# A change to a kernel

A Trainium2 kernel in Tile for eight cores. Each change is traced through the code before it is run; then its result is given, and at the end why.

## The inputs

From the reference program:

~~~python
kernel_name = 'mk_seq_preln_d1_jaxref_r2_0fa339'
~~~

The reference program's inputs, by name, type and shape, before any split over the cores:

~~~text
L0_attn_x: bfloat16 [2, 4096, 512]
L0_attn_ln_gamma: bfloat16 [512]
L0_attn_ln_beta: bfloat16 [512]
L0_attn_W_in: bfloat16 [2048, 512]
L0_attn_conv_w: bfloat16 [1024, 1, 4]
L0_attn_conv_b: bfloat16 [1024]
L0_attn_A_log: bfloat16 [1024, 16]
L0_attn_D_param: bfloat16 [1024]
L0_attn_W_xproj: bfloat16 [33, 1024]
L0_attn_W_dt: bfloat16 [1024, 33]
L0_attn_b_dt: bfloat16 [1024]
L0_attn_W_out: bfloat16 [512, 1024]
L0_ffn_cond: bfloat16 [4, 2048, 256]
L0_ffn_mask: bfloat16 [4, 2048]
L0_ffn_W_shared: bfloat16 [512, 512]
L0_ffn_W_expert: bfloat16 [512, 512]
L0_ffn_W_gate: bfloat16 [512, 7]
L0_ffn_bias: bfloat16 [512]
~~~

## The kernel

This version passes the check below.

~~~python
from concourse import mybir
import concourse.bass as bass
DT = mybir.dt
ALU = mybir.AluOpType
ACTF = mybir.ActivationFunctionType
AX = mybir.AxisListType
BF = DT.bfloat16
FP = DT.float32
T = 512
NCH = 8
NS = 16
EPS = 1e-5
CH4 = ("core_b", "hbm")
def input_shard_spec():
    return {
        "L0_attn_conv_w": (CH4, None, None),
        "L0_attn_conv_b": (CH4,),
        "L0_attn_A_log": (CH4, None),
        "L0_attn_D_param": (CH4,),
        "L0_attn_W_dt": (CH4, None),
        "L0_attn_b_dt": (CH4,),
        "L0_attn_W_xproj": (None, CH4),
        "L0_attn_W_out": (None, CH4),
    }
def kernel(tc, ins, outs):
    nc = tc.nc
    V, S, G, PE = nc.vector, nc.scalar, nc.gpsimd, nc.tensor
    x_in = ins["L0_attn_x"]
    out = outs[0]
    pid = nc.partition_id()
    b = pid // 4
    q = pid % 4
    xgd = [nc.dram_tensor(f"xgd{c}", [8, 128, 512], BF) for c in range(NCH)]
    cd = [nc.dram_tensor(f"cd{c}", [NS, T], BF) for c in range(NCH)]
    og = [nc.dram_tensor(f"og{c}", [8, 128, 512], BF) for c in range(NCH)]
    import contextlib
    with contextlib.ExitStack() as es:
        cp = es.enter_context(tc.tile_pool(name="const", bufs=1))
        pers = es.enter_context(tc.tile_pool(name="pers", bufs=1))
        wk = es.enter_context(tc.tile_pool(name="wk", bufs=2))
        sm = es.enter_context(tc.tile_pool(name="sm", bufs=4))
        ap_ = es.enter_context(tc.tile_pool(name="ap", bufs=7))
        gp = es.enter_context(tc.tile_pool(name="gp", bufs=3))
        psw = es.enter_context(tc.psum_pool(name="psw", bufs=3))
        psy = es.enter_context(tc.psum_pool(name="psy", bufs=2))
        psm = es.enter_context(tc.psum_pool(name="psm", bufs=3))
        rvd = [nc.dram_tensor(f"rvd{c}", [128, 8, 256], BF) for c in range(NCH)]
        recv = rvd
        g0 = [pers.tile([128, T], BF, name="g0B"), pers.tile([128, T], BF, name="g0C"), pers.tile([8, T], BF, name="g0D")]
        xpd = [nc.dram_tensor(f"xpd{c}", [8, 33, T], BF) for c in range(NCH)]
        idf = cp.tile([128, 128], FP, name="idf")
        ident = cp.tile([128, 128], BF, name="ident")
        G.memset(idf[:], 1.0)
        G.affine_select(out=idf[:], in_=idf[:], pattern=[[-1, 128]], compare_op=ALU.is_equal,
                        fill=0.0, base=0, channel_multiplier=1)
        V.tensor_copy(out=ident[:], in_=idf[:])
        dmat = cp.tile([128, 129], BF, name="dmat")
        V.memset(dmat[:], 0.0)
        V.tensor_copy(out=dmat[:, 1:129], in_=idf[:])
        V.tensor_sub(out=dmat[:, 0:128], in0=dmat[:, 0:128], in1=ident[:])
        drep = cp.tile([128, 129, NS], BF, name="drep")
        V.tensor_copy(out=drep[:], in_=dmat[:].unsqueeze(2).to_broadcast([128, 129, NS]))
        mhalf = cp.tile([128, 4], FP, name="mhalf")
        V.memset(mhalf[:], -0.5)
        ones1 = cp.tile([1, 128], BF, name="ones1")
        V.memset(ones1[:], 1.0)
        def load(shape, src, name, eng=None, dt=BF):
            t = cp.tile(shape, dt, name=name)
            (eng or nc.sync).dma_start(out=t[:], in_=src)
            return t
        def x_own_tile(t, tok):
            nc.sync.dma_start(out=t, in_=x_in[bass.ds(b, 1), tok, :].rearrange("o p f -> (o p) f"))
        def ln_tiles(xts, res, slow):
            n = len(xts)
            mv = sm.tile([128, 4, 2], FP, name="mv")
            for i, xt in enumerate(xts):
                st = sm.tile([128, 6], FP, name="bst")
                V.bn_stats(out=st[:], in_=xt[:])
                V.bn_aggr(out=mv[:, i, :], in_=st[:])
            vv = sm.tile([128, 4], FP, name="vv")
            V.tensor_scalar(out=vv[:, 0:n], in0=mv[:, 0:n, 1], scalar1=1.0 + EPS, scalar2=EPS * EPS,
                            op0=ALU.mult, op1=ALU.add)
            rs = sm.tile([128, 4], FP, name="rs")
            G.tensor_tensor(out=rs[:, 0:n], in0=vv[:, 0:n], in1=mhalf[:, 0:n], op=ALU.pow)
            for _ in range(slow):
                yield
            for i, xt in enumerate(xts):
                xn = wk.tile([128, 512], BF, name="xn")
                V.tensor_scalar(out=xn[:], in0=xt[:], scalar1=mv[:, i, 0:1], scalar2=rs[:, i:i + 1],
                                op0=ALU.subtract, op1=ALU.mult)
                tp = psm.tile([128, 4, 128], BF, name="tp", tag="mm")
                for k in range(4):
                    PE.transpose(out=tp[:, k, :], in_=xn[:, k * 128:(k + 1) * 128], identity=ident[:])
                if slow:
                    yield
                S.copy(res[i], tp[:].rearrange("p a b -> p (a b)"))
        def x_chunk(c):
            t = [wk.tile([128, 512], BF, name="x0", tag="xt", bufs=4) for j in range(4)]
            for j in range(4):
                x_own_tile(t[j][:], slice(c * T + j * 128, c * T + (j + 1) * 128))
            return t
        x0 = x_chunk(0)
        win = wk.tile([128, 4, 512], BF, name="win", tag="wnat", bufs=1)
        W_in = ins["L0_attn_W_in"]
        nc.scalar.dma_start(out=win[:, 0:2, :], in_=W_in[bass.ds(q * 256, 256), :].rearrange("(m p) k -> p m k", p=128))
        nc.scalar.dma_start(out=win[:, 2:4, :], in_=W_in[bass.ds(q * 256 + 1024, 256), :].rearrange("(m p) k -> p m k", p=128))
        gam = load([128, 4], ins["L0_attn_ln_gamma"][:].rearrange("(k p) -> p k", p=128), "gam")
        bet = load([128, 4], ins["L0_attn_ln_beta"][:].rearrange("(k p) -> p k", p=128), "bet")
        cw = load([128, 2, 4], ins["L0_attn_conv_w"][:].rearrange("(m p) o k -> p m (o k)", p=128), "cw")
        cb = load([128, 2], ins["L0_attn_conv_b"][:].rearrange("(m p) -> p m", p=128), "cb")
        al = load([128, 2, NS], ins["L0_attn_A_log"][:].rearrange("(m p) n -> p m n", p=128), "al")
        dp = load([128, 2], ins["L0_attn_D_param"][:].rearrange("(m p) -> p m", p=128), "dp")
        wdt = load([128, 2, 33], ins["L0_attn_W_dt"][:].rearrange("(m p) k -> p m k", p=128), "wdt")
        bdt = load([128, 2], ins["L0_attn_b_dt"][:].rearrange("(m p) -> p m", p=128), "bdt")
        wxp = load([33, 256], ins["L0_attn_W_xproj"][:], "wxp")
        wout = load([128, 4, 256], ins["L0_attn_W_out"][:].rearrange("(j p) d -> p j d", p=128), "wout")
        wg = load([128, 4, 7], ins["L0_ffn_W_gate"][:].rearrange("(k p) e -> p k e", p=128), "wg")
        fb = load([1, 512], ins["L0_ffn_bias"][:].rearrange("(o f) -> o f", o=1), "fb")
        def f32(src, shape, name):
            t = cp.tile(shape, FP, name=name)
            V.tensor_copy(out=t[:], in_=src)
            return t
        gamf = f32(gam[:], [128, 4], "gamf")
        cbf = f32(cb[:], [128, 2], "cbf")
        cwf = f32(cw[:], [128, 2, 4], "cwf")
        dpf = f32(dp[:], [128, 2], "dpf")
        bdtf = f32(bdt[:], [128, 2], "bdtf")
        A = cp.tile([128, 2, NS], FP, name="A")
        S.activation(A[:], al[:], ACTF.Exp)
        V.tensor_scalar(out=A[:], in0=A[:], scalar1=-1.0, scalar2=None, op0=ALU.mult)
        Ab = cp.tile([128, 2, NS], FP, name="Ab")
        V.tensor_scalar(out=Ab[:], in0=A[:], scalar1=0.001, scalar2=None, op0=ALU.mult)
        iA = cp.tile([128, 2, NS], FP, name="iA")
        V.tensor_scalar(out=iA[:], in0=A[:], scalar1=1e-8, scalar2=None, op0=ALU.add)
        V.reciprocal(out=iA[:], in_=iA[:])
        iAb = cp.tile([128, 2, NS], BF, name="iAb")
        V.tensor_copy(out=iAb[:], in_=iA[:])
        iAr = cp.tile([128, 2, NS], FP, name="iAr")
        V.tensor_copy(out=iAr[:], in_=iAb[:])
        wt = cp.tile([128, 4, 4, 128], BF, name="wt")
        biasx = cp.tile([128, 4], FP, name="biasx")
        bps = psm.tile([128, 4], FP, name="bps", tag="mm")
        for k in range(4):
            tp = psm.tile([128, 4, 128], BF, name="tp", tag="mm")
            for m in range(4):
                PE.transpose(out=tp[:, m, :], in_=win[:, m, k * 128:(k + 1) * 128], identity=ident[:])
            wraw = wk.tile([128, 4, 128], BF, name="wraw", bufs=1)
            S.copy(wraw[:], tp[:])
            V.tensor_scalar(out=wt[:, k, :, :], in0=wraw[:], scalar1=gamf[:, k:k + 1], scalar2=None, op0=ALU.mult)
            for m in range(4):
                PE.matmul(bps[:, m:m + 1], lhsT=wraw[:, m, :], rhs=bet[:, k:k + 1], start=(k == 0 and m == 0),
                          stop=(k == 3 and m == 3), skip_group_check=True)
        V.tensor_copy(out=biasx[:], in_=bps[:])
        cdg = cp.tile([128, 2, 4, 128], BF, name="cdg")
        idg = cp.tile([128, 2, NS, 128], BF, name="idg")
        for m in range(2):
            for k in range(4):
                V.tensor_scalar(out=cdg[:, m, k, :], in0=ident[:], scalar1=cwf[:, m, k:k + 1], scalar2=None, op0=ALU.mult)
        wxT = cp.tile([128, 2, 33], BF, name="wxT")
        tp = psm.tile([128, 2, 34], BF, name="tpx", tag="mm")
        for m in range(2):
            PE.transpose(out=tp[:, m, 0:33], in_=wxp[:, m * 128:(m + 1) * 128], identity=ident[0:33, 0:33])
        V.tensor_copy(out=wxT[:], in_=tp[:, :, 0:33])
        selF = cp.tile([128, NS], FP, name="selF")
        V.tensor_reduce(out=selF[:], in_=idf[:].rearrange("p (r n) -> p n r", n=NS), axis=AX.X, op=ALU.add)
        bp2 = cp.tile([128, 2], FP, name="bp2")
        V.tensor_reduce(out=bp2[:], in_=idf[:].rearrange("p (h r) -> p h r", h=2), axis=AX.X, op=ALU.add)
        b82 = cp.tile([8, 2], FP, name="b82")
        V.tensor_reduce(out=b82[:], in_=idf[0:8, 0:8].rearrange("p (h r) -> p h r", h=2), axis=AX.X, op=ALU.add)
        pm = cp.tile([128, 1], FP, name="pm")
        V.tensor_copy(out=pm[:], in_=bp2[:, bass.ds(b, 1)])
        pm8 = cp.tile([8, 1], FP, name="pm8")
        V.tensor_copy(out=pm8[:], in_=b82[:, bass.ds(b, 1)])
        sel = cp.tile([128, NS], BF, name="sel")
        V.tensor_scalar(out=sel[:], in0=selF[:], scalar1=pm[:, 0:1], scalar2=None, op0=ALU.mult)
        wdB = cp.tile([128, 2, 128], BF, name="wdB")
        wdC = cp.tile([128, 2, 128], BF, name="wdC")
        wd0 = cp.tile([8, 2, 128], BF, name="wd0")
        for m in range(2):
            for o, dst in ((1, wdB), (17, wdC)):
                rep = wk.tile([128, 8, NS], BF, name="rep", bufs=1)
                V.tensor_copy(out=rep[:], in_=wdt[:, m, o:o + NS].unsqueeze(1).to_broadcast([128, 8, NS]))
                tp = psm.tile([128, 128], BF, name="tpw", tag="mm")
                PE.transpose(out=tp[:], in_=rep[:].rearrange("p r n -> p (r n)"), identity=ident[:])
                V.tensor_scalar(out=dst[:, m, :], in0=tp[:], scalar1=pm[:, 0:1], scalar2=None, op0=ALU.mult)
            rep0 = wk.tile([128, 8], BF, name="rep0")
            V.tensor_copy(out=rep0[:], in_=wdt[:, m, 0:1].to_broadcast([128, 8]))
            tp = psm.tile([8, 128], BF, name="tpw0", tag="mm")
            PE.transpose(out=tp[:], in_=rep0[:], identity=ident[:])
            V.tensor_scalar(out=wd0[:, m, :], in0=tp[:], scalar1=pm8[:, 0:1], scalar2=None, op0=ALU.mult)
        iAT = cp.tile([NS, 2, 128], BF, name="iAT")
        for m in range(2):
            tp = psm.tile([NS, 128], BF, name="tpi", tag="mm")
            PE.transpose(out=tp[:], in_=iAb[:, m, :], identity=ident[:])
            V.tensor_copy(out=iAT[:, m, :], in_=tp[:])
        woT = cp.tile([128, 2, 512], BF, name="woT")
        wsT = cp.tile([128, 4, 512], BF, name="wsT")
        weT = cp.tile([128, 4, 512], BF, name="weT")
        carry = [cp.tile([128, NS], BF, name=f"carry{m}") for m in range(2)]
        def late_weights():
            for m in range(2):
                for n in range(NS):
                    V.tensor_scalar(out=idg[:, m, n, :], in0=ident[:], scalar1=iAr[:, m, n:n + 1], scalar2=None, op0=ALU.mult)
        def ffn_weights():
            for m in range(2):
                tp = psm.tile([128, 4, 128], BF, name="tp", tag="mm")
                for j in range(4):
                    PE.transpose(out=tp[:, j, :], in_=wout[:, j, m * 128:(m + 1) * 128], identity=ident[:])
                S.copy(woT[:, m, :], tp[:].rearrange("p a b -> p (a b)"))
                yield
            for nm, dst in (("L0_ffn_W_shared", wsT), ("L0_ffn_W_expert", weT)):
                src = wk.tile([128, 4, 512], BF, name="wffn", tag="wnat", bufs=1)
                nc.sync.dma_start(out=src[:], in_=ins[nm][:].rearrange("(j p) k -> p j k", p=128))
                for k in range(4):
                    tp = psm.tile([128, 4, 128], BF, name="tp", tag="mm")
                    for j in range(4):
                        PE.transpose(out=tp[:, j, :], in_=src[:, j, k * 128:(k + 1) * 128], identity=ident[:])
                    S.copy(dst[:, k, :], tp[:].rearrange("p a b -> p (a b)"))
                    yield
        cc = es.enter_context(tc.collective(
            replica_groups=[list(range(8))],
            shared_outs=[t[:] for t in recv + g0 + xgd[1:] + xpd[1:] + og], sems=4 * NCH))
        sems = cc.sems
        st = [dict() for _ in range(NCH)]
        def fe0(c):
            d = st[c]
            xt = wk.tile([128, 512], BF, name="xt", tag="xt", bufs=4)
            nc.sync.dma_start(out=xt[:], in_=x_in[bass.ds(b, 1), bass.ds(q * 128 + c * T, 128), :].rearrange("o p f -> (o p) f"))
            yield
            snd = wk.tile([128, 512], BF, name="xsnd", bufs=1)
            yield from ln_tiles([xt], [snd[:]], 6)
            n = cc.remote_dma_broadcast_einops(xgd[c][:], snd[:], remote_sem=sems[4 * c], repeat="R p f -> S R p f")
            cc.wait_inc(sems[4 * c], n, acquire=[xgd[c][:]])
            xnT = wk.tile([128, 4, 4, 128], BF, name="xnT", bufs=2)
            nc.sync.dma_start(out=xnT[:].rearrange("p j k t -> p j (k t)"),
                              in_=xgd[c][bass.ds(b * 4, 4)].rearrange("j p f -> p j f"))
            d["xnT"] = xnT
            yield
        def in_proj_x(c):
            d = st[c]
            xnT = d["xnT"]
            xpre = wk.tile([128, 2, T + 3], BF, name="xpre", bufs=2)
            d["xpre"] = xpre
            if c == 0:
                V.memset(xpre[:, :, 0:3], 0.0)
            else:
                S.copy(xpre[:, :, 0:3], st[c - 1]["xpre"][:, :, T:T + 3])
            for m in range(2):
                ps = psm.tile([128, T], FP, name="ps_in", tag="mm")
                for k in range(4):
                    PE.matmul(ps[:], lhsT=wt[:, k, m, :], rhs=xnT[:, :, k, :], start=(k == 0), stop=(k == 3))
                yield
                S.activation(xpre[:, m, 3:T + 3], ps[:], ACTF.Identity, bias=biasx[:, m:m + 1])
            yield
        def act_group(c1, c2):
            jobs = []
            fins = []
            if c1 is not None:
                d1 = st[c1]
                dtt = wk.tile([128, 2, T], FP, name="dtt")
                d1["dt"] = dtt
                gB, gC, gD = d1["g"]
                def mk_dt(m):
                    def pe():
                        ps = psm.tile([128, T], FP, name="ps_dt", tag="mm")
                        PE.matmul(ps[:], lhsT=wdB[:, m, :], rhs=gB[:], start=True, stop=False)
                        PE.matmul(ps[:], lhsT=wdC[:, m, :], rhs=gC[:], start=False, stop=False)
                        PE.matmul(ps[:], lhsT=wd0[:, m, :], rhs=gD[:], start=False, stop=True)
                        return ps
                    def act(ps):
                        S.activation(dtt[:, m, :], ps[:], ACTF.Softplus, bias=bdtf[:, m:m + 1])
                    return pe, act
                def fin():
                    V.tensor_scalar(out=dtt[:], in0=dtt[:], scalar1=0.001, scalar2=None, op0=ALU.add)
                fins.append(fin)
                jobs += [mk_dt(0), mk_dt(1)]
            if c2 is not None:
                d2 = st[c2]
                xs = wk.tile([128, 2, T], BF, name="xs", bufs=3)
                zs = wk.tile([128, 2, T], BF, name="zs", bufs=4)
                d2["xs"], d2["zs"] = xs, zs
                def mk_cv(m):
                    def pe():
                        ps = psm.tile([128, T], FP, name="ps_cv", tag="mm")
                        for k in range(4):
                            PE.matmul(ps[:], lhsT=cdg[:, m, k, :], rhs=d2["xpre"][:, m, k:k + T], start=(k == 0), stop=(k == 3))
                        return ps
                    def act(ps):
                        S.activation(xs[:, m, :], ps[:], ACTF.Silu, bias=cbf[:, m:m + 1])
                    return pe, act
                def mk_z(m):
                    def pe():
                        ps = psm.tile([128, T], FP, name="ps_z", tag="mm")
                        for k in range(4):
                            PE.matmul(ps[:], lhsT=wt[:, k, 2 + m, :], rhs=d2["xnT"][:, :, k, :], start=(k == 0), stop=(k == 3))
                        return ps
                    def act(ps):
                        S.activation(zs[:, m, :], ps[:], ACTF.Silu, bias=biasx[:, 2 + m:3 + m])
                    return pe, act
                jobs += [mk_cv(0), mk_cv(1), mk_z(0), mk_z(1)]
            fl = []
            na = 0
            for i, (pe, act) in enumerate(jobs):
                fl.append(pe())
                if len(fl) - na == 3:
                    jobs[na][1](fl[na])
                    na += 1
                yield "hold" if na else None
            while na < len(jobs):
                jobs[na][1](fl[na])
                na += 1
            yield
            for f in fins:
                f()
        def xproj(c):
            d = st[c]
            xs = d["xs"]
            ps = psm.tile([33, T], FP, name="ps_xp", tag="mm")
            for m in range(2):
                PE.matmul(ps[:], lhsT=wxT[:, m, :], rhs=xs[:, m, :], start=(m == 0), stop=(m == 1))
            yield
            xpb = wk.tile([33, T], BF, name="xpb", bufs=1)
            S.copy(xpb[:], ps[:])
            sem = sems[4 * c + 1]
            if c == 0:
                d["g"] = g0
                n = 0
                for t, lo, hi in ((g0[0], 1, 17), (g0[1], 17, 33), (g0[2], 0, 1)):
                    n += cc.remote_dma_broadcast_einops(t[:], xpb[lo:hi, :], remote_sem=sem, repeat="R p f -> S (R p) f")
                cc.wait_inc(sem, n, acquire=[t[:] for t in g0])
            else:
                n = cc.remote_dma_broadcast_einops(xpd[c][:], xpb[:], remote_sem=sem, repeat="R p f -> S R p f")
                cc.wait_inc(sem, n, acquire=[xpd[c][:]])
                gb = wk.tile([128, T], BF, name="gb")
                gc = wk.tile([128, T], BF, name="gc")
                gd = wk.tile([8, T], BF, name="gd")
                d["g"] = [gb, gc, gd]
                for r in range(8):
                    nc.sync.dma_start(out=gb[r * 16:r * 16 + 16, :], in_=xpd[c][r, 1:17, :])
                    nc.sync.dma_start(out=gc[r * 16:r * 16 + 16, :], in_=xpd[c][r, 17:33, :])
                nc.sync.dma_start(out=gd[:], in_=xpd[c][:, 0, :])
            yield
        def x_tr(c):
            d = st[c]
            xs = d["xs"]
            tp = psm.tile([128, 4, 2, 128], BF, name="tp_xT", tag="mm")
            for i in range(4):
                for m in range(2):
                    PE.transpose(out=tp[:, i, m, :], in_=xs[:, m, i * 128:(i + 1) * 128], identity=ident[:])
            yield
            xT = wk.tile([128, 4, 2, 128], BF, name="xT", bufs=3)
            S.copy(xT[:], tp[:])
            d["xT"] = xT
            yield
        def fe2(c):
            d = st[c]
            gB, gC, gD = d["g"]
            psc = psm.tile([NS, T], FP, name="ps_c", tag="mm")
            PE.matmul(psc[:], lhsT=sel[:], rhs=gC[:], start=True, stop=True)
            psb = psm.tile([128, 4, NS], FP, name="ps_bt", tag="mm")
            for i in range(4):
                PE.matmul(psb[:, i, :], lhsT=gB[:, i * 128:(i + 1) * 128], rhs=sel[:], start=True, stop=True,
                          skip_group_check=True)
            yield
            crow = wk.tile([NS, T], BF, name="crow", bufs=1)
            S.copy(crow[:], psc[:])
            nc.sync.dma_start(out=cd[c][:], in_=crow[:])
            bT = wk.tile([128, 4, NS], BF, name="bT")
            V.tensor_copy(out=bT[:], in_=psb[:])
            d["crow"] = crow
            yield
            bl = wk.tile([128, NS], BF, name="bl", bufs=3)
            V.tensor_tensor(out=bl[:], in0=drep[:, 128, :], in1=bT[:, 3, :], op=ALU.mult)
            d["bl"] = bl
            bd = wk.tile([128, 4, 129, NS], BF, name="bd")
            d["bd"] = bd
            for i in range(4):
                V.tensor_tensor(out=bd[:, i], in0=drep[:], in1=bT[:, i, :].unsqueeze(1).to_broadcast([128, 129, NS]), op=ALU.mult)
                yield
        def fe3(c):
            d = st[c]
            gB = d["g"][0]
            psb2 = psm.tile([NS, T], FP, name="ps_b", tag="mm")
            PE.matmul(psb2[:], lhsT=sel[:], rhs=gB[:], start=True, stop=True)
            yield
            crow = d["crow"]
            cbp = wk.tile([NS, T], BF, name="cbp", bufs=1)
            V.tensor_tensor(out=cbp[:], in0=psb2[:], in1=crow[:], op=ALU.mult)
            xg = wk.tile([128, 2, T], BF, name="xg")
            d["xg"] = xg
            yield
            for m in range(2):
                ps = psm.tile([128, T], FP, name="ps_g", tag="mm")
                PE.matmul(ps[:], lhsT=iAT[:, m, :], rhs=cbp[:], start=True, stop=True)
                yield
                V.scalar_tensor_tensor(out=xg[:, m, :], in0=ps[:], scalar=dpf[:, m:m + 1], in1=d["xs"][:, m, :],
                                       op0=ALU.add, op1=ALU.mult)
        def load_cbc(c, ng):
            t = wk.tile([128, 4, T], BF, name="cbc", bufs=3)
            nc.sync.dma_start(out=t[:].rearrange("p n t -> p (n t)"),
                              in_=cd[c][ng * 4:ng * 4 + 4, :].rearrange("n t -> (n t)").partition_broadcast(128))
            st[c].setdefault("cbc", {})[ng] = t
        SL = [(c, ng, m, k) for c in range(NCH) for ng in range(4) for m in range(2) for k in range(4)]
        NSL = len(SL)
        LA, LW, LAG = 6, 2, 8
        at, wps, gts, cgs = {}, {}, {}, {}
        def emit_a(s):
            c, ng, m, k = SL[s]
            n = ng * 4 + k
            a = ap_.tile([128, T], FP, name="a")
            S.activation(a[:], st[c]["dt"][:, m, :], ACTF.Exp, scale=A[:, m, n:n + 1])
            at[s] = a
        def emit_w(s):
            c, ng, m, k = SL[s]
            n = ng * 4 + k
            d = st[c]
            wp = psw.tile([128, T], FP, name="wp")
            for i in range(4):
                w = 129 if i < 3 else 128
                PE.matmul(wp[:, i * 128:i * 128 + w], lhsT=d["xT"][:, i, m, :], rhs=d["bd"][:, i, 0:w, n],
                          start=(i == 0), stop=(i == 3 and c == 0), skip_group_check=True)
            if c > 0:
                p = st[c - 1]
                PE.matmul(wp[:, 0:1], lhsT=p["xT"][:, 3, m, :], rhs=p["bl"][:, n:n + 1],
                          start=False, stop=True, skip_group_check=True)
            wps[s] = wp
        def emit_scan(s):
            c, ng, m, k = SL[s]
            n = ng * 4 + k
            g = s // 4
            if k == 0:
                gts[g] = gp.tile([128, 4, T], BF, name="gt")
            gt = gts[g]
            V.tensor_tensor_scan(out=gt[:, k, :], data0=wps.pop(s)[:], data1=at.pop(s)[:],
                                 initial=(0.0 if c == 0 else carry[m][:, n:n + 1]), op0=ALU.add, op1=ALU.mult)
            if k == 3:
                if c < NCH - 1:
                    G.tensor_copy(out=carry[m][:, ng * 4:ng * 4 + 4], in_=gt[:, :, T - 1])
                cg = gp.tile([128, 4, T], BF, name="cg", bufs=2)
                G.tensor_tensor(out=cg[:], in0=gt[:], in1=st[c]["cbc"][ng][:], op=ALU.mult)
                cgs[g] = cg
                del gts[g]
        def emit_y(s):
            c, ng, m, k = SL[s]
            n = ng * 4 + k
            d = st[c]
            if n == 0:
                d[("yp", m)] = psy.tile([128, T], FP, name=f"yp{m}", bufs=1)
                if m == 0:
                    d["yz"] = wk.tile([128, 2, T], BF, name="yz")
            yp = d[("yp", m)]
            PE.matmul(yp[:], lhsT=idg[:, m, n, :], rhs=cgs[s // 4][:, k, :], start=(n == 0), stop=False)
            if n == NS - 1:
                PE.matmul(yp[:], lhsT=ident[:], rhs=d["xg"][:, m, :], start=False, stop=True)
                V.tensor_tensor(out=d["yz"][:, m, :], in0=yp[:], in1=d["zs"][:, m, :], op=ALU.mult)
        def be1(c):
            d = st[c]
            snd = wk.tile([128, 8, 4, 64], BF, name="snd", bufs=1)
            for j in range(4):
                ps = psm.tile([128, T], FP, name="ps_o", tag="mm")
                for m in range(2):
                    PE.matmul(ps[:], lhsT=woT[:, m, j * 128:(j + 1) * 128], rhs=d["yz"][:, m, :], start=(m == 0), stop=(m == 1))
                S.copy(snd[:, :, j, :], ps[:].rearrange("p (s t) -> p s t", s=8))
                yield
            n = cc.remote_dma_broadcast_einops(recv[c][:], snd[:].rearrange("p s j t -> p s (j t)"), remote_sem=sems[4 * c + 2],
                                               rearrange="R p S f -> S p R f")
            cc.wait_inc(sems[4 * c + 2], n, acquire=[recv[c][:]])
            yield
        def be2(c):
            d = st[c]
            xr = wk.tile([128, 512], BF, name="xr", bufs=1)
            for h in range(2):
                nc.sync.dma_start(out=xr[h * 64:(h + 1) * 64, :], in_=x_in[h, bass.ds(pid * 64 + c * T, 64), :])
            rt = wk.tile([128, 8, 256], BF, name="rt", bufs=1)
            nc.sync.dma_start(out=rt[:], in_=recv[c][:])
            for _ in range(7):
                yield
            rv = rt[:].rearrange("p r (j t) -> p r j t", j=4)
            ps = psm.tile([128, 512], FP, name="ps_x2", tag="mm")
            PE.matmul(ps[:], lhsT=ident[:], rhs=xr[:], start=True, stop=False, skip_group_check=True)
            for h in range(2):
                for r in range(4):
                    for j in range(4):
                        PE.matmul(ps[h * 64:(h + 1) * 64, j * 128:(j + 1) * 128], lhsT=rv[:, h * 4 + r, j, :], rhs=ident[:],
                                  start=False, stop=(h == 1 and r == 3 and j == 3), skip_group_check=True)
            yield
            yield
            x2 = wk.tile([128, 512], FP, name="x2", bufs=1)
            s1 = sm.tile([128, 1], FP, name="s1")
            S.activation(x2[:], ps[:], ACTF.Identity, accum_out=s1[:])
            yield
            nmu = sm.tile([128, 1], FP, name="nmu")
            V.tensor_scalar(out=nmu[:], in0=s1[:], scalar1=-1.0 / 512, scalar2=None, op0=ALU.mult)
            yield
            jk = wk.tile([128, 512], BF, name="jk", bufs=1)
            s2 = sm.tile([128, 1], FP, name="s2")
            S.activation(jk[:], x2[:], ACTF.Square, bias=nmu[:], accum_out=s2[:])
            yield
            vv = sm.tile([128, 1], FP, name="vv2")
            V.tensor_scalar(out=vv[:], in0=s2[:], scalar1=1.0 / 512, scalar2=EPS, op0=ALU.mult, op1=ALU.add)
            rs = sm.tile([128, 1], FP, name="rs2")
            G.tensor_tensor(out=rs[:], in0=vv[:], in1=mhalf[:, 0:1], op=ALU.pow)
            xf = wk.tile([128, 512], BF, name="xf", bufs=1)
            G.tensor_scalar(out=xf[:], in0=x2[:], scalar1=nmu[:, 0:1], scalar2=rs[:, 0:1], op0=ALU.add, op1=ALU.mult)
            for _ in range(6):
                yield
            tp = psm.tile([128, 4, 128], BF, name="tp", tag="mm")
            for k in range(4):
                PE.transpose(out=tp[:, k, :], in_=xf[:, k * 128:(k + 1) * 128], identity=ident[:])
            yield
            xfT = wk.tile([128, 4, 128], BF, name="xfT", bufs=1)
            S.copy(xfT[:], tp[:])
            yield
            pg = psm.tile([128, 7], FP, name="ps_gate", tag="mm")
            for k in range(4):
                PE.matmul(pg[:], lhsT=xfT[:, k, :], rhs=wg[:, k, :], start=(k == 0), stop=(k == 3))
            yield
            lg = sm.tile([128, 8], FP, name="lg")
            V.memset(lg[:, 7:8], -3.0e38)
            V.tensor_copy(out=lg[:, 0:7], in_=pg[:])
            m8 = sm.tile([128, 8], FP, name="m8")
            V.max(out=m8[:], in_=lg[:])
            nm = sm.tile([128, 1], FP, name="nm")
            V.tensor_scalar(out=nm[:], in0=m8[:, 0:1], scalar1=-1.0, scalar2=None, op0=ALU.mult)
            p1 = psm.tile([128, 512], FP, name="ps_sh", tag="mm")
            for k in range(4):
                PE.matmul(p1[:], lhsT=xfT[:, k, :], rhs=wsT[:, k, :], start=(k == 0), stop=False)
            PE.matmul(p1[:], lhsT=ones1[:], rhs=fb[:], start=False, stop=True)
            yield
            e2 = sm.tile([128, 2], FP, name="e2")
            S.activation(e2[:], m8[:, 0:2], ACTF.Exp, bias=nm[:])
            sh = wk.tile([128, 512], FP, name="sh", bufs=1)
            S.copy(sh[:], p1[:])
            G.tensor_tensor(out=sh[:], in0=sh[:], in1=x2[:], op=ALU.add)
            yield
            den = sm.tile([128, 1], FP, name="den")
            V.tensor_add(out=den[:], in0=e2[:, 0:1], in1=e2[:, 1:2])
            V.reciprocal(out=den[:], in_=den[:])
            ew = sm.tile([128, 2], FP, name="ew")
            V.tensor_scalar(out=ew[:], in0=e2[:], scalar1=den[:, 0:1], scalar2=None, op0=ALU.mult)
            wsum = sm.tile([128, 1], FP, name="wsum")
            V.tensor_add(out=wsum[:], in0=ew[:, 0:1], in1=ew[:, 1:2])
            yield
            yield
            yield
            p2 = psm.tile([128, 512], FP, name="ps_ex", tag="mm")
            for k in range(4):
                PE.matmul(p2[:], lhsT=xfT[:, k, :], rhs=weT[:, k, :], start=(k == 0), stop=(k == 3))
            yield
            yield
            ot = wk.tile([128, 512], BF, name="ot")
            V.scalar_tensor_tensor(out=ot[:], in0=p2[:], scalar=wsum[:, 0:1], in1=sh[:], op0=ALU.mult, op1=ALU.add)
            yield
            n = cc.remote_dma_broadcast_einops(og[c][:], ot[:], remote_sem=sems[4 * c + 3], repeat="R p f -> S R p f")
            cc.wait_inc(sems[4 * c + 3], n, acquire=[og[c][:]])
            for h in range(2):
                nc.sync.dma_start(out=out[h, c * T:(c + 1) * T, :].rearrange("(r p) f -> r p f", r=8),
                                  in_=og[c][:, h * 64:(h + 1) * 64, :])
            yield
        def run(g):
            for _ in g:
                pass
        es.enter_context(tc.manual_schedule(engines={mybir.EngineType.PE, mybir.EngineType.Activation,
                                                     mybir.EngineType.DVE, mybir.EngineType.Pool}))
        def ln_chunk(c, xts):
            xnT = wk.tile([128, 4, 4, 128], BF, name="xnT", bufs=2)
            run(ln_tiles(xts, [xnT[:, j].rearrange("p a b -> p (a b)") for j in range(4)], 0))
            st[c]["xnT"] = xnT
        ln_chunk(0, x0)
        x1 = x_chunk(1)
        run(in_proj_x(0))
        run(act_group(None, 0))
        run(xproj(0))
        late_weights()
        ln_chunk(1, x1)
        run(in_proj_x(1))
        run(x_tr(0))
        run(fe2(0))
        run(act_group(0, 1))
        for ng in range(3):
            load_cbc(0, ng)
        def chain(*gs):
            for g in gs:
                if g is not None:
                    yield from g
        cur = [0]
        def until(j):
            while cur[0] < j:
                yield
        next_a = next_w = 0
        bstream = []
        for c in range(NCH):
            p1 = c + 1 < NCH
            p2 = c + 2 < NCH
            bg = chain(fe3(0) if c == 0 else None,
                       xproj(1) if c == 0 else None,
                       fe0(2) if c == 0 else None,
                       fe2(c + 1) if p1 else None,
                       x_tr(c + 1) if p1 else None,
                       in_proj_x(c + 2) if p2 else None,
                       until(9),
                       fe3(c + 1) if p1 else None,
                       act_group(c + 1 if p1 else None, c + 2 if p2 else None) if p1 else None,
                       xproj(c + 2) if p2 else None,
                       fe0(c + 3) if c + 3 < NCH else None)
            if c == 0:
                bstream.append(ffn_weights())
            hold = False
            done = False
            for j in range(32):
                s = c * 32 + j
                cur[0] = j
                if j == 9 and c > 0:
                    bstream += [be1(c - 1), be2(c - 1)]
                while next_w < NSL and next_w <= s + LW and (next_w // 32 == c or j >= 32 - LW):
                    emit_w(next_w)
                    next_w += 1
                if not hold or next_a <= s:
                    while next_a < NSL and next_a <= s + LA:
                        emit_a(next_a)
                        next_a += 1
                for _ in range(2 if c == 0 else 1):
                    if not done:
                        try:
                            hold = next(bg) == "hold"
                        except StopIteration:
                            done = True
                            hold = False
                emit_scan(s)
                while bstream:
                    try:
                        next(bstream[0])
                        break
                    except StopIteration:
                        bstream.pop(0)
                if j % 8 == 7:
                    nxt = c * 4 + j // 8 + 3
                    if nxt < NCH * 4:
                        load_cbc(nxt // 4, nxt % 4)
                if s >= LAG:
                    emit_y(s - LAG)
            if not done:
                print("bg left over", c)
                run(bg)
        for s in range(NSL - LAG, NSL):
            emit_y(s)
        for g in bstream:
            run(g)
        run(be1(NCH - 1))
        run(be2(NCH - 1))
~~~

## The check

Each version is built for the chip and then run in the instruction-level simulator with its race detector on. The run must end, and the outputs must be finite and agree with the reference within bounds. A version can fail by a data race, a semaphore race, a deadlock, NaN or inf, wrong values, a read of memory that it has not written, or a refusal by the build. The simulator fills memory that was never written with NaN and refuses most reads of bytes that still belong to an earlier tile. Tile gives a tile its slot at its first write; tiles of one tag take their slots in the order in which the code first writes them, while other ready work may be reordered; a deadlock over slots is found when the kernel is built.

## Change 1, to the kernel above

~~~diff
--- before.py
+++ after.py
@@ -39,7 +39,7 @@
         pers = es.enter_context(tc.tile_pool(name="pers", bufs=1))
         wk = es.enter_context(tc.tile_pool(name="wk", bufs=2))
         sm = es.enter_context(tc.tile_pool(name="sm", bufs=4))
-        ap_ = es.enter_context(tc.tile_pool(name="ap", bufs=7))
+        ap_ = es.enter_context(tc.tile_pool(name="ap", bufs=11))
         gp = es.enter_context(tc.tile_pool(name="gp", bufs=3))
         psw = es.enter_context(tc.psum_pool(name="psw", bufs=3))
         psy = es.enter_context(tc.psum_pool(name="psy", bufs=2))
@@ -54,12 +54,14 @@
         G.affine_select(out=idf[:], in_=idf[:], pattern=[[-1, 128]], compare_op=ALU.is_equal,
                         fill=0.0, base=0, channel_multiplier=1)
         V.tensor_copy(out=ident[:], in_=idf[:])
-        dmat = cp.tile([128, 129], BF, name="dmat")
+        dmat = cp.tile([128, 65], BF, name="dmat")
         V.memset(dmat[:], 0.0)
-        V.tensor_copy(out=dmat[:, 1:129], in_=idf[:])
-        V.tensor_sub(out=dmat[:, 0:128], in0=dmat[:, 0:128], in1=ident[:])
-        drep = cp.tile([128, 129, NS], BF, name="drep")
-        V.tensor_copy(out=drep[:], in_=dmat[:].unsqueeze(2).to_broadcast([128, 129, NS]))
+        for h in range(2):
+            hs = slice(h * 64, h * 64 + 64)
+            V.tensor_copy(out=dmat[hs, 1:65], in_=idf[hs, hs])
+            V.tensor_sub(out=dmat[hs, 0:64], in0=dmat[hs, 0:64], in1=ident[hs, hs])
+        drep = cp.tile([128, 65, NS], BF, name="drep")
+        V.tensor_copy(out=drep[:], in_=dmat[:].unsqueeze(2).to_broadcast([128, 65, NS]))
         mhalf = cp.tile([128, 4], FP, name="mhalf")
         V.memset(mhalf[:], -0.5)
         ones1 = cp.tile([1, 128], BF, name="ones1")
@@ -302,7 +304,7 @@
             na = 0
             for i, (pe, act) in enumerate(jobs):
                 fl.append(pe())
-                if len(fl) - na == 3:
+                if len(fl) - na == 2:
                     jobs[na][1](fl[na])
                     na += 1
                 yield "hold" if na else None
@@ -370,13 +372,14 @@
             d["crow"] = crow
             yield
             bl = wk.tile([128, NS], BF, name="bl", bufs=3)
-            V.tensor_tensor(out=bl[:], in0=drep[:, 128, :], in1=bT[:, 3, :], op=ALU.mult)
+            V.tensor_tensor(out=bl[:], in0=drep[:, 64, :], in1=bT[:, 3, :], op=ALU.mult)
             d["bl"] = bl
-            bd = wk.tile([128, 4, 129, NS], BF, name="bd")
+            bd = wk.tile([128, 4, 65, NS], BF, name="bd")
             d["bd"] = bd
             for i in range(4):
-                V.tensor_tensor(out=bd[:, i], in0=drep[:], in1=bT[:, i, :].unsqueeze(1).to_broadcast([128, 129, NS]), op=ALU.mult)
-                yield
+                V.tensor_tensor(out=bd[:, i], in0=drep[:], in1=bT[:, i, :].unsqueeze(1).to_broadcast([128, 65, NS]), op=ALU.mult)
+                if i % 2:
+                    yield
         def fe3(c):
             d = st[c]
             gB = d["g"][0]
@@ -386,7 +389,7 @@
             crow = d["crow"]
             cbp = wk.tile([NS, T], BF, name="cbp", bufs=1)
             V.tensor_tensor(out=cbp[:], in0=psb2[:], in1=crow[:], op=ALU.mult)
-            xg = wk.tile([128, 2, T], BF, name="xg")
+            xg = wk.tile([128, 2, T], BF, name="xg", bufs=3)
             d["xg"] = xg
             yield
             for m in range(2):
@@ -402,7 +405,7 @@
             st[c].setdefault("cbc", {})[ng] = t
         SL = [(c, ng, m, k) for c in range(NCH) for ng in range(4) for m in range(2) for k in range(4)]
         NSL = len(SL)
-        LA, LW, LAG = 6, 2, 8
+        LA, LW, LAG = 10, 2, 11
         at, wps, gts, cgs = {}, {}, {}, {}
         def emit_a(s):
             c, ng, m, k = SL[s]
@@ -415,14 +418,16 @@
             n = ng * 4 + k
             d = st[c]
             wp = psw.tile([128, T], FP, name="wp")
-            for i in range(4):
-                w = 129 if i < 3 else 128
-                PE.matmul(wp[:, i * 128:i * 128 + w], lhsT=d["xT"][:, i, m, :], rhs=d["bd"][:, i, 0:w, n],
-                          start=(i == 0), stop=(i == 3 and c == 0), skip_group_check=True)
+            for i in range(8):
+                w = 65 if i < 7 else 64
+                h = slice(i % 2 * 64, i % 2 * 64 + 64)
+                PE.matmul(wp[:, i * 64:i * 64 + w], lhsT=d["xT"][h, i // 2, m, :], rhs=d["bd"][h, i // 2, 0:w, n],
+                          start=(i == 0), stop=(i == 7 and c == 0), skip_group_check=True)
             if c > 0:
                 p = st[c - 1]
-                PE.matmul(wp[:, 0:1], lhsT=p["xT"][:, 3, m, :], rhs=p["bl"][:, n:n + 1],
-                          start=False, stop=True, skip_group_check=True)
+                PE.matmul(wp[:, 0:1], lhsT=p["xT"][64:128, 3, m, :], rhs=p["bl"][64:128, n:n + 1],
+                          start=False, stop=False, skip_group_check=True)
+                PE.matmul(wp[:, 0:1], lhsT=ident[:], rhs=carry[m][:, n:n + 1], start=False, stop=True, skip_group_check=True)
             wps[s] = wp
         def emit_scan(s):
             c, ng, m, k = SL[s]
@@ -432,11 +437,11 @@
                 gts[g] = gp.tile([128, 4, T], BF, name="gt")
             gt = gts[g]
             V.tensor_tensor_scan(out=gt[:, k, :], data0=wps.pop(s)[:], data1=at.pop(s)[:],
-                                 initial=(0.0 if c == 0 else carry[m][:, n:n + 1]), op0=ALU.add, op1=ALU.mult)
+                                 initial=0.0, op0=ALU.add, op1=ALU.mult)
             if k == 3:
                 if c < NCH - 1:
                     G.tensor_copy(out=carry[m][:, ng * 4:ng * 4 + 4], in_=gt[:, :, T - 1])
-                cg = gp.tile([128, 4, T], BF, name="cg", bufs=2)
+                cg = gp.tile([128, 4, T], BF, name="cg", bufs=3)
                 G.tensor_tensor(out=cg[:], in0=gt[:], in1=st[c]["cbc"][ng][:], op=ALU.mult)
                 cgs[g] = cg
                 del gts[g]
@@ -473,7 +478,7 @@
                 nc.sync.dma_start(out=xr[h * 64:(h + 1) * 64, :], in_=x_in[h, bass.ds(pid * 64 + c * T, 64), :])
             rt = wk.tile([128, 8, 256], BF, name="rt", bufs=1)
             nc.sync.dma_start(out=rt[:], in_=recv[c][:])
-            for _ in range(7):
+            for _ in range(6):
                 yield
             rv = rt[:].rearrange("p r (j t) -> p r j t", j=4)
             ps = psm.tile([128, 512], FP, name="ps_x2", tag="mm")
@@ -502,7 +507,7 @@
             G.tensor_tensor(out=rs[:], in0=vv[:], in1=mhalf[:, 0:1], op=ALU.pow)
             xf = wk.tile([128, 512], BF, name="xf", bufs=1)
             G.tensor_scalar(out=xf[:], in0=x2[:], scalar1=nmu[:, 0:1], scalar2=rs[:, 0:1], op0=ALU.add, op1=ALU.mult)
-            for _ in range(6):
+            for _ in range(5):
                 yield
             tp = psm.tile([128, 4, 128], BF, name="tp", tag="mm")
             for k in range(4):
@@ -540,8 +545,6 @@
             V.tensor_scalar(out=ew[:], in0=e2[:], scalar1=den[:, 0:1], scalar2=None, op0=ALU.mult)
             wsum = sm.tile([128, 1], FP, name="wsum")
             V.tensor_add(out=wsum[:], in0=ew[:, 0:1], in1=ew[:, 1:2])
-            yield
-            yield
             yield
             p2 = psm.tile([128, 512], FP, name="ps_ex", tag="mm")
             for k in range(4):
@@ -598,7 +601,6 @@
                        fe2(c + 1) if p1 else None,
                        x_tr(c + 1) if p1 else None,
                        in_proj_x(c + 2) if p2 else None,
-                       until(9),
                        fe3(c + 1) if p1 else None,
                        act_group(c + 1 if p1 else None, c + 2 if p2 else None) if p1 else None,
                        xproj(c + 2) if p2 else None,
@@ -610,8 +612,8 @@
             for j in range(32):
                 s = c * 32 + j
                 cur[0] = j
-                if j == 9 and c > 0:
-                    bstream += [be1(c - 1), be2(c - 1)]
+                if j == LAG + 1 and c > 0:
+                    bstream.append(chain(be1(c - 1), be2(c - 1)))
                 while next_w < NSL and next_w <= s + LW and (next_w // 32 == c or j >= 32 - LW):
                     emit_w(next_w)
                     next_w += 1
@@ -627,12 +629,11 @@
                             done = True
                             hold = False
                 emit_scan(s)
-                while bstream:
+                for g in list(bstream):
                     try:
-                        next(bstream[0])
-                        break
+                        next(g)
                     except StopIteration:
-                        bstream.pop(0)
+                        bstream.remove(g)
                 if j % 8 == 7:
                     nxt = c * 4 + j // 8 + 3
                     if nxt < NCH * 4:
~~~

### Trace

1. The hunks in diff order.
   - Pool `ap` goes from 7 to 11 slots.
   - `dmat`/`drep` go from 129 columns to 65, built per 64-partition half.
   - `act_group` drains at two open PSUM tiles (tag `mm`) instead of three.
   - `bl` reads column 64; `bd` is `[128, 4, 65, NS]`; `fe2` yields twice in the `bd` loop.
   - `xg` gets 3 slots.
   - `LA, LW, LAG` become 10, 2, 11.
   - `emit_w` issues eight K=64 matmuls, a half-height `bl` matmul, and a new `ident`×`carry` matmul into `wp`.
   - The scan starts at 0.0; `cg` gets 3 slots.
   - `be2` loses four yields; `until(9)` goes.
   - `be1`/`be2` are chained and appended at j = 12, and every generator in `bstream` advances each slot.

2. `ap`. At slot s, `emit_a` reaches s+10 before `emit_scan(s)` pops `at[s]`. Live tiles are s to s+10, which is 11, equal to the slots. Tile s+10 reuses the slot of s-1, whose scan is already issued. Closed.

3. Space per partition. Additions: `ap` 4×2048 = 8192, `xg` 2048, `cg` 4096. Savings: `bd` 2×(16512-8320) = 16384, `drep` 2048, `dmat` 128. The net is 4224 bytes less. Closed.

4. The difference matrix. For h=1, `dmat[64:128, 1:65]` takes `idf[64:128, 64:128]`, then columns 0..63 lose the identity. Row p has -1 at p mod 64 and +1 one column later. Both inputs of `tensor_sub` start on the same partition, so the Vector quadrant rule is met. Column 64 is nonzero on partitions 63 and 127; the `[64:128]` slice of `bl` keeps only token 511. Values are right.

5. `emit_w` values. For i=0, partitions 0:64 of `xT[:, 0]` write columns 0..64 with `start=True`. For i=1, partitions 64:128 write 64..128. For i=7, `w` is 64 and columns 448..511 are written. `start` clears the bank's bits, so column 64 is set by i=0 and accumulated by i=1, while 65..128 are overwritten. Arithmetic is right if the writes land in issue order.

6. Carry. The scan computes (wp + state)·a, so adding `carry` to column 0 equals the old initial value. Does any carry read precede its write? `emit_w` of chunk c+1 starts at j=30 of chunk c; its group 0 columns were copied by `G.tensor_copy(out=carry...` at j=3. The overwrite in chunk c+1 comes at k=3, after the group's four `emit_w` calls. At c=0 the read is skipped. Closed.

7. Background count in a middle chunk, one `next(bg)` per j. `fe2` takes j0-3, `x_tr` j4-5, `in_proj_x` j6-8, `fe3` j9-12, `act_group` j13-19, `xproj` j20-21, `fe0` j22-30. That is 31 yields, and the 32nd call ends it. The `dtt` add in `fin` runs at j20; `emit_a` first wants chunk c+1 at j22. Hold spans j15-19, while `next_a` already stands at 25. In chunk 0 at two calls per j, `fin` runs at j17. At c=6 it runs at j13. No read of an unwritten `dtt`.

8. `cg` and `yz`. `cg` of group g is written at s=4g+3 and last read by `emit_y` at 4g+14; group g+3 writes at 4g+15. Three slots hold. `yz` of c-1 has its last half at j=31+11-32=10; `be1(c-1)` starts at j=12. `xg(c+1)` is written at j12-13 and `xg(c-1)` last read at j10, with three slots. Closed.

9. Can tag `mm`, with three slots, deadlock now that streams interleave? The `be` chain allocates `ps_o` and copies it inside each of j12-15. It holds `ps_x2` j23-25. In the next chunk it holds `tp` j1-2, `pg` j3-4, `p1` j4-5 and `p2` j7-9. The chain has 31 yields and ends at j11, before the next is appended at j12. Against step 7: at j0 `psc` and `psb` are live, both read at j1 before `tp`. At j4 `tp_xT`, `pg` and `p1` make three. At j14 two `act_group` tiles plus `ps_o` make three, with act 0 issued before `ps_o`. In chunk 0, `ffn_weights` adds one tile, copied at once, to at most two. Every reuse follows its reader in trace order, so no cycle forms.

10. Tail. After the loop the last eleven `emit_y` calls run, then the remaining part of the chunk-6 chain, then `be1(7)` and `be2(7)`. The single-slot tiles `snd`, `rt`, `x2` and `sh` are used serially. Semaphore indices do not change. Closed.

11. Back to step 5's condition. The operands `d["xT"][h, i // 2, m, :]` and `d["bd"][h, i // 2, 0:w, n]` start at partition 0 for even i and 64 for odd i. The Trainium skill's page on TensorE states that the row tile follows the operands' start partition, and that matmuls in distinct row groups run concurrently. So i=0 and i=1 occupy disjoint halves of the array.

12. Both write `wp`, one `[128, T]` FP tile of 2048 bytes, which is exactly one bank, over all four quadrants. Is anything between them? They are adjacent on the tensor queue with no other engine's instruction between, so the only order is queue order. The skill's PSUM page says different row tiles may not access the same bank at the same time, that the ISA does not prevent it, and that software must synchronise. It reports a collision measured at four or more fp32 columns; each write here has 64 or 65. Column 64 is also shared, an accumulate onto the neighbour's write.

13. Does the build's dependency tracking close this? Tile gives two TensorE instructions queue order only, described as enough except across row tiles, for which each row tile needs its own PSUM tile. Here one tile serves both. The pattern repeats seven times per `emit_w`, for all 256 slots.

14. Did the earlier code have this shape? Its `emit_w` used all 128 rows. `ps_dt` mixes K=128 with K=8 at partition 0, which overlap in rows. `be2` splits by output partitions, a column-tile split. Disjoint row tiles into one bank are new.

15. Other matmuls in the group: the `bl` matmul uses rows 64:128 like i=7, so it shares that row tile. The `ident`×`carry` matmul uses all rows and overlaps both. These add no new disjoint pair.

16. Weighing. Slots, counts, carry and arithmetic close. One fault remains: adjacent matmuls from row tiles 0 and 64 into the single bank of `wp`, met at the first `emit_w(0)`. A detector that follows bank conflicts would report it there. A simulator that treats the tensor queue as strictly ordered would let it through with right values, so a pass stays quite possible. The forecast is a PSUM bank conflict.

Verdict before the run: it fails with a data race (chance of passing: 43 in 100).

### Result

The version failed with a data race.

~~~text
concourse.bass_interp.WorkerRaceCondition: Worker process crashed during simulation: 1 (exit code 1), 2 (exit code 1), 3 (exit code 1), 4 (exit code 1), 5 (exit code 1), 6 (exit code 1), 7 (exit code 1), 8 (exit code 1)
Worker 1 raised bass_rust.PsumBankConflict: PSUM bank conflict (core 0): PE WRITE(wp_611) and the earlier PE WRITE(wp_611) both use PSUM bank 0, partitions 0-31, and nothing orders them: the earlier instruction is PE instruction #288 and engine PE is only synchronized with PE instructions through #262. PSUM collision: two Tensor Engine matmuls from different row tiles (stationary operands at SBUF partitions 0 and 64, tiling mode 64x128) write the same PSUM bank quadrant (partitions 0-127 and 0-127) without ordering. The PE array runs different row tiles of one tiling mode concurrently; on trn2 [cut]
Prior Instruction I-612 :  PE Matmult wait:S[DVE_88]>=116 out=[dt.float32@wp_611_set:[[512, 128], [1, 65]]] in=[dt.bfloat16@bd_562_set:[[4160, 64], [16, 65]], dt.bfloat16@xT_546_set:[[1024, 64], [1, 128]]] start_tensor_calc=True stop_tensor_calc=False tile_size=(64, 128) tile_position=(0, 0) ldweights=False  layer=timed_kernel
Current Instruction I-613 :  PE Matmult out=[dt.float32@wp_611_set+64:[[512, 128], [1, 65]]] in=[dt.bfloat16@bd_562_set+266240:[[4160, 64], [16, 65]], dt.bfloat16@xT_546_set+65536:[[1024, 64], [1, 128]]] start_tensor_calc=False stop_tensor_calc=False tile_size=(64, 128) tile_position=(64, 0) ldweights=False  layer=timed_kernel
Prior Instruction Traceback:
File "kernel.py", line 618, in kernel
emit_w(next_w)
File "kernel.py", line 424, in emit_w
PE.matmul(wp[:, i * 64:i * 64 + w], lhsT=d["xT"][h, i // 2, m, :], rhs=d["bd"][h, i // 2, 0:w, n],
~~~

## Trying a fix

Steps 11 to 13 found this. I-612 is i=0 (tile_position (0, 0)) and I-613 is i=1 ((64, 0)), both in `wp_611`, at columns 0 and 64. PE is synchronized only through #262, while the earlier write is #288. A repair needs one row tile throughout `wp`, including the `bl` matmul.

~~~diff
--- before.py
+++ after.py
@@ -200,4 +200,7 @@
         weT = cp.tile([128, 4, 512], BF, name="weT")
         carry = [cp.tile([128, NS], BF, name=f"carry{m}") for m in range(2)]
+        xTz = [cp.tile([128, 4, 2, 2, 128], BF, name=f"xTz{r}") for r in range(2)]
+        for t in xTz:
+            V.memset(t[:], 0.0)
         def late_weights():
             for m in range(2):
@@ -351,7 +354,12 @@
                     PE.transpose(out=tp[:, i, m, :], in_=xs[:, m, i * 128:(i + 1) * 128], identity=ident[:])
             yield
-            xT = wk.tile([128, 4, 2, 128], BF, name="xT", bufs=3)
-            S.copy(xT[:], tp[:])
+            xT = xTz[c % 2]
+            for h in range(2):
+                hs = slice(h * 64, h * 64 + 64)
+                S.copy(xT[hs, :, h, :, :], tp[hs, :, :, :])
+            xl = wk.tile([128, 2, 128], BF, name="xl", bufs=3)
+            S.copy(xl[:], xT[:, 3, 1, :, :])
             d["xT"] = xT
+            d["xl"] = xl
             yield
         def fe2(c):
@@ -421,10 +429,9 @@
             for i in range(8):
                 w = 65 if i < 7 else 64
-                h = slice(i % 2 * 64, i % 2 * 64 + 64)
-                PE.matmul(wp[:, i * 64:i * 64 + w], lhsT=d["xT"][h, i // 2, m, :], rhs=d["bd"][h, i // 2, 0:w, n],
+                PE.matmul(wp[:, i * 64:i * 64 + w], lhsT=d["xT"][:, i // 2, i % 2, m, :], rhs=d["bd"][:, i // 2, 0:w, n],
                           start=(i == 0), stop=(i == 7 and c == 0), skip_group_check=True)
             if c > 0:
                 p = st[c - 1]
-                PE.matmul(wp[:, 0:1], lhsT=p["xT"][64:128, 3, m, :], rhs=p["bl"][64:128, n:n + 1],
+                PE.matmul(wp[:, 0:1], lhsT=p["xl"][:, m, :], rhs=p["bl"][:, n:n + 1],
                           start=False, stop=False, skip_group_check=True)
                 PE.matmul(wp[:, 0:1], lhsT=ident[:], rhs=carry[m][:, n:n + 1], start=False, stop=True, skip_group_check=True)
~~~

Every matmul into `wp` now spans 128 rows; zeros in `xTz` cancel the other half, so the 65-column `bd` stays. Two `xTz` suffice: chunk c-1's last reader precedes the copy for c+1, and `xl` keeps the tail in three slots. Space grows by 8192 + 1536 - 6144 = 3584 bytes, below the 4224 that step 3 saved. A later fault hidden by the early stop, or a padding surprise, is the remaining risk; a pass is likely. Chance of passing: 82 in 100.

The patched version passed the check.

The pass confirms that the masked full-height matmuls clear the report and give right values; the patched version was not run on a chip. It cures the fault and adds no wait between matmuls. It gives up the half-height contraction and some saved space; the 65-column `bd` stays. "A repair needs one row tile throughout `wp`" is too narrow: one PSUM tile per row tile would also separate the writes.

## Why change 1 failed

The deciding rule stands in the Trainium skill's PSUM page and in the message: matmuls from different row tiles of one tiling mode may not write one bank quadrant at once, and software must order them. Before the change each `emit_w` matmul took its operands over all 128 partitions, so the writes into a `wp` bank came from a single row tile and queue order was enough.

A chip would be harmed: that page reports error 1004 for such writes at four or more fp32 columns.

On a chip. This kernel's chip run: not run.

The trace in hindsight. The trace's forecast was right. Steps 11 to 13 decided it.

Step 15 is false where it says that the later matmuls "add no new disjoint pair". The `bl` matmul on rows 64:128 is row-disjoint from `i` = 0, 2, 4 and 6, all writing the same `wp` bank: four further pairs for each slot with c > 0, not adjacent ones. The patched version widens that matmul as well.

The recounts hold: 4224 bytes saved by the change, 31 background yields in a middle chunk, 31 chain yields from j=12 to j=10 of the next chunk, with the chain ending in the call at j=11, `fin` at j20, and seven adjacent pairs in each of 256 slots.

The failing run settles step 16's doubt: the detector does not take tensor queue order as enough between row tiles. The patched version ran to its end and passed, so the check met no second fault behind the first.

To carry over. When a matmul is split along its contraction into partition slices, check whether slices starting at different row tiles write the same PSUM bank and quadrant. Queue order on TensorE does not keep those writes apart when the slices run in one tiling mode, whereas zero-masking one operand over all 128 rows keeps a single row tile.
